# A change to a kernel

A Trainium2 kernel in Tile for eight cores. Each change is traced through the code before it is run; then its result is given, and at the end why.

## The inputs

From the reference program:

~~~python
kernel_name = 'mk_xattn_seq_d1_seqx_r2_9f31bb'
~~~

The reference program's inputs, by name, type and shape, before any split over the cores:

~~~text
x: bfloat16 [16, 512, 512]
ctx_1024: bfloat16 [16, 512, 512]
L0_xattn_wq: bfloat16 [512, 512]
L0_xattn_wk: bfloat16 [512, 512]
L0_xattn_wv: bfloat16 [512, 512]
L0_xattn_bq: bfloat16 [512]
L0_xattn_bk: bfloat16 [512]
L0_xattn_bv: bfloat16 [512]
L0_xattn_wo: bfloat16 [512, 512]
L0_xattn_bo: bfloat16 [512]
L0_xattn_ln1_g: bfloat16 [512]
L0_xattn_ln1_b: bfloat16 [512]
L0_xattn_ln2_g: bfloat16 [512]
L0_xattn_ln2_b: bfloat16 [512]
L0_xattn_w1: bfloat16 [512, 2048]
L0_xattn_b1: bfloat16 [2048]
L0_xattn_w2: bfloat16 [2048, 512]
L0_xattn_b2: bfloat16 [512]
~~~

## The kernel

This version passes the check below.

~~~python
from contextlib import ExitStack
import ml_dtypes
import numpy as np
import concourse.bass as bass
import concourse.tile as tile
from concourse import mybir
from concourse.libnrt import PhysicalAddress, get_dma_mask_from_physical
from concourse.replica_groups import logical_to_physical_core_id
BF = mybir.dt.bfloat16
F32 = mybir.dt.float32
ACT = mybir.ActivationFunctionType
ALU = mybir.AluOpType
W = "L0_xattn_"
B, S, D, H, HD, FF = 2, 512, 512, 16, 32, 2048
NEG = -1e30
EPS = 1e-5
SCALE = 1.0 / 32.0 ** 0.5
def input_shard_spec():
    s = (("core_a", "core_b", "hbm"), None, None)
    return {"x": s, "ctx_1024": s}
def _tables():
    p = np.arange(128)
    t = np.zeros((128, 4 * 128 + 512), np.float32)
    t[:, 0:128] = np.eye(128)
    for r in range(4):
        t[32 * r, 128:256] = -1.0
        t[32 * r, 256:384] = -1.0
        for i in range(26):
            d = p - 5 * i
            t[32 * r + 1 + i, 128:256] = np.where(d < 0, 0.0, 2.0 ** (25.0 * np.clip(d, 0, 5)))
            t[:, 384 + 32 * r + 1 + i] = np.where((d >= 0) & (d < 5), -(2.0 ** (-25.0 * np.clip(d, 0, 4) - 10)), 0.0)
    t[:, 512:1024] = np.where(np.arange(512)[None, :] <= p[:, None] + 384, 0.0, NEG)
    return t.astype(ml_dtypes.bfloat16)
def _send_all(tc, every, mine, store):
    n = len(mine)
    with tc.collective(replica_groups=[list(range(8))], shared_outs=[e[:] for e in every], sems=n) as cc:
        for arm in tc.SwitchCoreId([mybir.EngineType.Pool, mybir.EngineType.SP], n=128):
            rank = arm.logical % 8
            base = arm.logical - rank
            dst = logical_to_physical_core_id(base, arm.node_id_4)
            pa = PhysicalAddress.from_phys(dst, node_id=arm.node_id_4)
            if rank == 0:
                cc.wait_entry_barrier(synchronizes=[e[:] for e in every])
                cnt = 0
                for r in range(1, 8):
                    src = logical_to_physical_core_id(base + r, arm.node_id_4)
                    cnt += get_dma_mask_from_physical(src, dst).bit_count()
                for i in range(n):
                    cc.wait_inc(cc.sems[i], cnt, acquire=[every[i][:]])
                    store(i)
            else:
                mask = get_dma_mask_from_physical(int(arm) % 128, dst)
                for i in range(n):
                    cc.remote_dma(every[i][:, rank - 1, :], mine[i][:], remote_sem=cc.sems[i],
                                  pid=pa.pnc, routing_id=pa.rid, dma_engine_mask=mask)
def kernel(tc, ins, outs):
    nc = tc.nc
    out = outs[0]
    x_in, c_in = ins["x"], ins["ctx_1024"]
    w = lambda n: ins[W + n]
    P = 128
    with ExitStack() as st:
        def pool(name, bufs=1, **kw):
            return st.enter_context(tc.tile_pool(name=name, bufs=bufs, **kw))
        const = pool("const")
        wts = pool("wts")
        work = pool("work", 2)
        ps_att = pool("ps_att", 2, space=bass.MemoryType.PSUM)
        ps_mm = pool("ps_mm", 2, space=bass.MemoryType.PSUM)
        ps_pv = pool("ps_pv", 1, space=bass.MemoryType.PSUM)
        ps_tr = pool("ps_tr", 1, space=bass.MemoryType.PSUM)
        mine = [const.tile([P, D], BF, name=f"mine{i}") for i in range(8)]
        x2 = [[const.tile([P, D], F32, name=f"x2_{b}_{t}") for t in range(4)] for b in range(B)]
        early = st.enter_context(ExitStack())
        acts = early.enter_context(tc.tile_pool(name="acts", bufs=1))
        ppool = early.enter_context(tc.tile_pool(name="probs", bufs=2))
        ctx_t, x_t = [], []
        for b in range(B):
            ctx_t.append(acts.tile([P, 4, D], BF, name=f"ctx{b}"))
            x_t.append(acts.tile([P, 4, D], BF, name=f"xin{b}"))
        tok = lambda ap, b: ap[b].rearrange("(t p) d -> p t d", p=P)
        wk_t = acts.tile([P, 4, D], BF, name="wk")
        wq_t = acts.tile([P, 4, D], BF, name="wq")
        wv_t = acts.tile([P, 4, D], BF, name="wv")
        wo_t = wts.tile([P, 4, D], BF, name="wo")
        w1_t = wts.tile([P, 4, FF], BF, name="w1")
        w2_t = wts.tile([P, 16, D], BF, name="w2")
        kxn = lambda ap: ap.rearrange("(k p) n -> p k n", p=P)
        nc.sync.dma_start(out=ctx_t[0][:], in_=tok(c_in, 0))
        nc.sync.dma_start(out=x_t[0][:], in_=tok(x_in, 0))
        nc.sync.dma_start(out=wk_t[:], in_=kxn(w("wk")))
        nc.sync.dma_start(out=wq_t[:], in_=kxn(w("wq")))
        vecs = const.tile([40, P], BF, name="vecs")
        row = 0
        for n, r in (("bq", 4), ("bk", 4), ("ln1_g", 4), ("ln1_b", 4), ("ln2_g", 4), ("ln2_b", 4), ("b1", 16)):
            nc.scalar.dma_start(out=vecs[row:row + r, :], in_=w(n).rearrange("(r p) -> r p", p=P))
            row += r
        nc.sync.dma_start(out=wv_t[:], in_=kxn(w("wv")))
        bvb = const.tile([P, D], BF, name="bvb")
        bob = const.tile([P, D], BF, name="bob")
        b2b = const.tile([P, D], BF, name="b2b")
        nc.sync.dma_start(out=bvb[:], in_=w("bv")[:].partition_broadcast(P))
        nc.sync.dma_start(out=ctx_t[1][:], in_=tok(c_in, 1))
        nc.sync.dma_start(out=x_t[1][:], in_=tok(x_in, 1))
        nc.sync.dma_start(out=wo_t[:], in_=kxn(w("wo")))
        nc.sync.dma_start(out=bob[:], in_=w("bo")[:].partition_broadcast(P))
        nc.sync.dma_start(out=b2b[:], in_=w("b2")[:].partition_broadcast(P))
        nc.sync.dma_start(out=w1_t[:], in_=kxn(w("w1")))
        nc.sync.dma_start(out=w2_t[:], in_=kxn(w("w2")))
        tab = nc.inline_tensor(_tables(), name="attn_tables")
        consts = const.tile([P, 4 * P + 512], BF, name="consts")
        nc.gpsimd.dma_start(out=consts[:], in_=tab[:])
        ident, umask, negsel = (consts[:, i * P:(i + 1) * P] for i in range(3))
        vcols = consts[:, 3 * P:4 * P]
        cmask = consts[:, 4 * P:4 * P + 512]
        mhalf = const.tile([P, 4], F32, name="mhalf")
        nc.gpsimd.memset(mhalf[:], -0.5)
        mx = [const.tile([P, 4, P], BF, name=f"mx{i}") for i in range(2)]
        for t in mx:
            for q in range(4):
                nc.vector.tensor_copy(t[:, q, :], vcols)
        vps = ps_tr.tile([P, 1024], BF, name="tr")
        nc.tensor.transpose(vps[:, 0:40], vecs[:], ident[0:40, 0:40])
        vec = const.tile([P, 40], F32, name="vec")
        nc.vector.tensor_copy(vec[:], vps[:, 0:40])
        V_BQ, V_BK, V_G1, V_B1, V_G2, V_B2, V_FF = 0, 4, 8, 12, 16, 20, 24
        vcol = lambda base, i: vec[:, base + i:base + i + 1]
        vt = [acts.tile([P, 4, H, HD + 1], BF, name=f"v{b}") for b in range(B)]
        for b in range(B):
            nc.gpsimd.memset(vt[b][:, :, :, HD:HD + 1], 1.0)
        def layernorm(srcs, dsts, eng):
            mv = work.tile([P, 4, 2], F32, name="mv", bufs=3)
            for t in range(4):
                s6 = work.tile([P, 6], F32, name="s6", bufs=4)
                nc.vector.bn_stats(out=s6[:], in_=srcs[t])
                nc.vector.bn_aggr(out=mv[:, t, :], in_=s6[:])
            ve = work.tile([P, 4], F32, name="ve", bufs=3)
            nc.vector.tensor_scalar(out=ve[:], in0=mv[:, :, 1], scalar1=EPS, scalar2=None, op0=ALU.add)
            rstd = work.tile([P, 4], F32, name="rstd", bufs=3)
            nc.gpsimd.tensor_tensor(out=rstd[:], in0=ve[:], in1=mhalf[:], op=ALU.pow)
            nmr = work.tile([P, 4], F32, name="nmr", bufs=3)
            nc.vector.scalar_tensor_tensor(out=nmr[:], in0=mv[:, :, 0], scalar=-1.0, in1=rstd[:],
                                           op0=ALU.mult, op1=ALU.mult)
            for t in range(4):
                eng.tensor_scalar(out=dsts[t], in0=srcs[t], scalar1=rstd[:, t:t + 1], scalar2=nmr[:, t:t + 1],
                                  op0=ALU.mult, op1=ALU.add)
        def transpose512(srcs):
            ps = ps_tr.tile([P, 1024], BF, name="tr")
            for t in range(4):
                nc.tensor.transpose(ps[:, t * P:(t + 1) * P], srcs[t], ident)
            return ps[:, 0:512]
        def affine_evac(dst, src, scale, bias):
            nc.scalar.activation(out=dst, in_=src, func=ACT.Identity, scale=scale, bias=bias)
        def proj_inputs(b):
            ctxT = [acts.tile([P, S], BF, name="ctxT", bufs=5) for _ in range(4)]
            for c in range(4):
                ps = transpose512([ctx_t[b][:, t, c * P:(c + 1) * P] for t in range(4)])
                nc.scalar.copy(out=ctxT[c][:], in_=ps)
            xn = [acts.tile([P, D], BF, name="xn", bufs=5) for _ in range(4)]
            layernorm([x_t[b][:, t, :] for t in range(4)], [t[:] for t in xn], nc.vector if b == 0 else nc.gpsimd)
            xT = [acts.tile([P, S], BF, name="xT", bufs=5) for _ in range(4)]
            for c in range(4):
                ps = transpose512([xn[t][:, c * P:(c + 1) * P] for t in range(4)])
                affine_evac(xT[c][:], ps, vcol(V_G1, c), vcol(V_B1, c))
            for t in range(4):
                nc.gpsimd.tensor_tensor(out=x2[b][t][:], in0=x_t[b][:, t, :], in1=bob[:], op=ALU.add)
            return ctxT, xT
        def proj_qk(wt, srcT, c, bias, name):
            ps = ps_mm.tile([P, 512], F32, name="mm")
            for k in range(4):
                nc.tensor.matmul(ps[:], lhsT=wt[:, k, c * P:(c + 1) * P], rhs=srcT[k][:], start=k == 0, stop=k == 3)
            dst = acts.tile([P, S], BF, name=name, bufs=5)
            nc.scalar.activation(out=dst[:], in_=ps[:], func=ACT.Identity, bias=bias, scale=1.0)
            return dst
        def proj_v(b, ctxT):
            for t in range(4):
                ps = ps_mm.tile([P, 512], F32, name="mm")
                for k in range(4):
                    nc.tensor.matmul(ps[:], lhsT=ctxT[k][:, t * P:(t + 1) * P], rhs=wv_t[:, k, :],
                                     start=k == 0, stop=k == 3)
                nc.vector.tensor_tensor(out=vt[b][:, t, :, 0:HD], in0=ps[:].rearrange("p (h e) -> p h e", h=H),
                                        in1=bvb[:].rearrange("p (h e) -> p h e", h=H), op=ALU.add)
        KOFF = [0, 512, 896, 1152]
        def attn_max(idx, qT, kT):
            m = mx[idx % 2]
            for qt in range(4):
                n = (qt + 1) * P
                for pr in range(2):
                    ps = ps_att.tile([P, 2, 512], F32, name="att")
                    for j in range(2):
                        r = 2 * pr + j
                        nc.tensor.matmul(ps[:, j, 0:n], lhsT=qT[32 * r:32 * r + 32, qt * P:(qt + 1) * P],
                                         rhs=kT[32 * r:32 * r + 32, 0:n], start=True, stop=True)
                    for j in range(2):
                        r = 2 * pr + j
                        junk = acts.tile([P, 512], BF, name="junk", bufs=2)
                        nc.vector.tensor_tensor_reduce(
                            out=junk[:, 0:n], in0=ps[:, j, 0:n], in1=cmask[:, 384 - qt * P:384 - qt * P + n],
                            scale=1.0, scalar=-3e38, op0=ALU.add, op1=ALU.max,
                            accum_out=m[:, qt, 32 * r:32 * r + 1])
            ps = transpose512([m[:, t, :] for t in range(4)])
            mT = acts.tile([P, S], BF, name="mT", bufs=2)
            nc.scalar.copy(out=mT[:], in_=ps)
            return mT
        def attn_probs(qT, kT, mT):
            pt = [ppool.tile([P, 2, 1280], BF, name=f"pt{pr}", bufs=2) for pr in range(2)]
            for kt in range(4):
                n = S - kt * P
                for pr in range(2):
                    ps = ps_att.tile([P, 2, 512], F32, name="att")
                    for j in range(2):
                        r = 2 * pr + j
                        rows = slice(32 * r, 32 * r + 32)
                        nc.tensor.matmul(ps[:, j, 0:n], lhsT=kT[rows, kt * P:(kt + 1) * P],
                                         rhs=qT[rows, kt * P:S], start=True, stop=False)
                    for j in range(2):
                        r = 2 * pr + j
                        rows = slice(32 * r, 32 * r + 32)
                        nc.tensor.matmul(ps[:, j, 0:P], lhsT=umask[rows, :], rhs=mT[rows, kt * P:(kt + 1) * P],
                                         start=False, stop=n == P)
                        if n > P:
                            nc.tensor.matmul(ps[:, j, P:n], lhsT=negsel[rows, :], rhs=mT[rows, (kt + 1) * P:S],
                                             start=False, stop=True)
                    dst = pt[pr][:, :, KOFF[kt]:KOFF[kt] + n]
                    nc.scalar.activation(out=dst, in_=ps[:, :, 0:n], func=ACT.Exp, scale=SCALE)
            return pt
        def attn_pv(b, g, pt, oT):
            osb = [acts.tile([P, P], BF, name="osb", bufs=8) for _ in range(4)]
            for half in range(2):
                ps = ps_pv.tile([P, 2, 4, HD + 1], F32, name="pv")
                for q2 in range(2):
                    qt = 2 * half + q2
                    for r in range(4):
                        for kt in range(qt + 1):
                            o = KOFF[kt] + (qt - kt) * P
                            nc.tensor.matmul(ps[:, q2, r, :], lhsT=pt[r // 2][:, r % 2, o:o + P],
                                             rhs=vt[b][:, kt, 4 * g + r, :], start=kt == 0, stop=kt == qt)
                rec = work.tile([P, 2, 4], F32, name="rec", bufs=4)
                nc.vector.reciprocal(out=rec[:], in_=ps[:, :, :, HD])
                for q2 in range(2):
                    nc.vector.tensor_tensor(
                        out=osb[2 * half + q2][:].rearrange("p (h e) -> p h e", h=4),
                        in0=ps[:, q2, :, 0:HD], in1=rec[:, q2, :].unsqueeze(2).to_broadcast([P, 4, HD]),
                        op=ALU.mult)
            ps = transpose512([o[:] for o in osb])
            nc.scalar.copy(out=oT[g][:], in_=ps)
        def out_proj(b, oT):
            for t in range(4):
                ps = ps_mm.tile([P, 512], F32, name="mm")
                for g in range(4):
                    nc.tensor.matmul(ps[:], lhsT=oT[g][:, t * P:(t + 1) * P], rhs=wo_t[:, g, :],
                                     start=g == 0, stop=g == 3)
                nc.vector.tensor_tensor(out=x2[b][t][:], in0=ps[:], in1=x2[b][t][:], op=ALU.add)
            h = [work.tile([P, D], BF, name="h", bufs=4) for _ in range(4)]
            layernorm([t[:] for t in x2[b]], [t[:] for t in h], nc.gpsimd)
            hT = [work.tile([P, S], BF, name="hT", bufs=8) for _ in range(4)]
            for c in range(4):
                ps = transpose512([h[t][:, c * P:(c + 1) * P] for t in range(4)])
                affine_evac(hT[c][:], ps, vcol(V_G2, c), vcol(V_B2, c))
            for t in range(4):
                nc.gpsimd.tensor_tensor(out=x2[b][t][:], in0=x2[b][t][:], in1=b2b[:], op=ALU.add)
            return hT
        def ffn(b, hT, after):
            gt = []
            for f in range(16):
                ps = ps_mm.tile([P, 512], F32, name="mm")
                for c in range(4):
                    nc.tensor.matmul(ps[:], lhsT=w1_t[:, c, f * P:(f + 1) * P], rhs=hT[c][:],
                                     start=c == 0, stop=c == 3)
                gf = work.tile([P, S], BF, name="gf", bufs=18)
                nc.scalar.activation(out=gf[:], in_=ps[:], func=ACT.Gelu, bias=vcol(V_FF, f), scale=1.0)
                gt.append(gf)
            for t in range(4):
                ps = ps_mm.tile([P, 512], F32, name="mm")
                for f in range(16):
                    nc.tensor.matmul(ps[:], lhsT=gt[f][:, t * P:(t + 1) * P], rhs=w2_t[:, f, :],
                                     start=f == 0, stop=f == 15)
                nc.vector.tensor_tensor(out=mine[b * 4 + t][:], in0=ps[:], in1=x2[b][t][:], op=ALU.add)
        hTs = []
        for b in range(B):
            ctxT, xT = proj_inputs(b)
            oT = [work.tile([P, S], BF, name="oT", bufs=8) for _ in range(4)]
            kq = []
            for g in range(4):
                kT = proj_qk(wk_t, ctxT, g, vcol(V_BK, g), "kT")
                qT = proj_qk(wq_t, xT, g, vcol(V_BQ, g), "qT")
                mT = attn_max(4 * b + g, qT, kT)
                if g == 0:
                    proj_v(b, ctxT)
                pt = attn_probs(qT, kT, mT)
                attn_pv(b, g, pt, oT)
            hTs.append(out_proj(b, oT))
        early.close()
        land = pool("land", reuse_waits="tile")
        every = [land.tile([P, 7, D], BF, name=f"every{i}") for i in range(8)]
        for b in range(B):
            ffn(b, hTs[b], None)
        ov = out.rearrange("(r b) (t p) d -> b t p r d", b=B, p=P)
        def store(i):
            o = ov[i // 4, i % 4]
            nc.sync.dma_start(out=o[:, 0:1, :], in_=mine[i][:].unsqueeze(1))
            nc.sync.dma_start(out=o[:, 1:8, :], in_=every[i][:])
        _send_all(tc, every, mine, store)
~~~

## The check

Each version is built for the chip and then run in the instruction-level simulator with its race detector on. The run must end, and the outputs must be finite and agree with the reference within bounds. A version can fail by a data race, a semaphore race, a deadlock, NaN or inf, wrong values, a read of memory that it has not written, or a refusal by the build. The simulator fills memory that was never written with NaN and refuses most reads of bytes that still belong to an earlier tile. Tile gives a tile its slot at its first write; tiles of one tag take their slots in the order in which the code first writes them, while other ready work may be reordered; a deadlock over slots is found when the kernel is built. The race detector takes semaphore waits and drains, with what follows from them, as order. Queue order serves between TensorE's matmuls and transposes, except in the row-tile case below; on another engine it does not order a compute instruction's write after an earlier compute instruction's read, whatever the distance. It also counts as data races, when nothing orders them, two engines on one PSUM bank and 32-partition quadrant, reads included; two matmuls from different row tiles of one tiling mode into one bank and quadrant; and two Pool instructions in which different Q7 cores both read or both write the same 16 partitions, the cores being counted from each operand's start partition. A wait on an engine's compute instruction covers its earlier compute instructions. Most reads of SBUF or PSUM bytes last written under another tensor's name are refused, padding included.

## Change 1, to the kernel above

~~~diff
--- before.py
+++ after.py
@@ -1,3 +1,4 @@
+from collections import deque
 from contextlib import ExitStack
 import ml_dtypes
 import numpy as np
@@ -15,21 +16,27 @@
 NEG = -1e30
 EPS = 1e-5
 SCALE = 1.0 / 32.0 ** 0.5
+SHIFT = 416.0
+SUM_LO, SUM_HI = 1e-33, 1e36
 def input_shard_spec():
     s = (("core_a", "core_b", "hbm"), None, None)
     return {"x": s, "ctx_1024": s}
 def _tables():
     p = np.arange(128)
-    t = np.zeros((128, 4 * 128 + 512), np.float32)
+    t = np.zeros((128, 5 * 128 + 512), np.float32)
     t[:, 0:128] = np.eye(128)
     for r in range(4):
-        t[32 * r, 128:256] = -1.0
-        t[32 * r, 256:384] = -1.0
+        for c in (128, 256):
+            t[32 * r, c:c + 128] = -1.0
+            t[32 * r + 27, c:c + 128] = SHIFT
+        t[:, 384 + 32 * r + 27] = 1.0
         for i in range(26):
             d = p - 5 * i
             t[32 * r + 1 + i, 128:256] = np.where(d < 0, 0.0, 2.0 ** (25.0 * np.clip(d, 0, 5)))
-            t[:, 384 + 32 * r + 1 + i] = np.where((d >= 0) & (d < 5), -(2.0 ** (-25.0 * np.clip(d, 0, 4) - 10)), 0.0)
-    t[:, 512:1024] = np.where(np.arange(512)[None, :] <= p[:, None] + 384, 0.0, NEG)
+            v = np.where((d >= 0) & (d < 5), -(2.0 ** (-25.0 * np.clip(d, 0, 4) - 10)), 0.0)
+            t[:, 384 + 32 * r + 1 + i] = v
+            t[32 * r + 1 + i, 512:640] = v
+    t[:, 640:1152] = np.where(np.arange(512)[None, :] <= p[:, None] + 384, 0.0, NEG)
     return t.astype(ml_dtypes.bfloat16)
 def _send_all(tc, every, mine, store):
     n = len(mine)
@@ -59,47 +66,47 @@
     x_in, c_in = ins["x"], ins["ctx_1024"]
     w = lambda n: ins[W + n]
     P = 128
+    PE, ACTE, DVE = mybir.EngineType.PE, mybir.EngineType.Activation, mybir.EngineType.DVE
     with ExitStack() as st:
         def pool(name, bufs=1, **kw):
             return st.enter_context(tc.tile_pool(name=name, bufs=bufs, **kw))
         const = pool("const")
-        wts = pool("wts")
         work = pool("work", 2)
-        ps_att = pool("ps_att", 2, space=bass.MemoryType.PSUM)
+        ps_att = pool("ps_att", 1, space=bass.MemoryType.PSUM)
         ps_mm = pool("ps_mm", 2, space=bass.MemoryType.PSUM)
         ps_pv = pool("ps_pv", 1, space=bass.MemoryType.PSUM)
         ps_tr = pool("ps_tr", 1, space=bass.MemoryType.PSUM)
         mine = [const.tile([P, D], BF, name=f"mine{i}") for i in range(8)]
         x2 = [[const.tile([P, D], F32, name=f"x2_{b}_{t}") for t in range(4)] for b in range(B)]
-        early = st.enter_context(ExitStack())
-        acts = early.enter_context(tc.tile_pool(name="acts", bufs=1))
-        ppool = early.enter_context(tc.tile_pool(name="probs", bufs=2))
-        ctx_t, x_t = [], []
-        for b in range(B):
-            ctx_t.append(acts.tile([P, 4, D], BF, name=f"ctx{b}"))
-            x_t.append(acts.tile([P, 4, D], BF, name=f"xin{b}"))
+        wo_t = const.tile([P, 4, D], BF, name="wo")
+        w1_t = const.tile([P, 4, FF], BF, name="w1")
+        w2_t = const.tile([P, 16, D], BF, name="w2")
+        attn_st = st.enter_context(ExitStack())
+        ap_ = attn_st.enter_context(tc.tile_pool(name="attn", bufs=1))
+        raw_st = attn_st.enter_context(ExitStack())
+        raw = raw_st.enter_context(tc.tile_pool(name="raw", bufs=1, side="right"))
         tok = lambda ap, b: ap[b].rearrange("(t p) d -> p t d", p=P)
-        wk_t = acts.tile([P, 4, D], BF, name="wk")
-        wq_t = acts.tile([P, 4, D], BF, name="wq")
-        wv_t = acts.tile([P, 4, D], BF, name="wv")
-        wo_t = wts.tile([P, 4, D], BF, name="wo")
-        w1_t = wts.tile([P, 4, FF], BF, name="w1")
-        w2_t = wts.tile([P, 16, D], BF, name="w2")
         kxn = lambda ap: ap.rearrange("(k p) n -> p k n", p=P)
-        nc.sync.dma_start(out=ctx_t[0][:], in_=tok(c_in, 0))
-        nc.sync.dma_start(out=x_t[0][:], in_=tok(x_in, 0))
-        nc.sync.dma_start(out=wk_t[:], in_=kxn(w("wk")))
-        nc.sync.dma_start(out=wq_t[:], in_=kxn(w("wq")))
+        ctx_t = [raw.tile([P, 4, D], BF, name=f"ctx{b}") for b in range(B)]
+        x_t = [raw.tile([P, 4, D], BF, name=f"xin{b}") for b in range(B)]
+        wk_t, wq_t, wv_t = (raw.tile([P, 4, D], BF, name=n) for n in ("wk", "wq", "wv"))
+        consts = const.tile([P, 5 * P + 512], BF, name="consts")
         vecs = const.tile([40, P], BF, name="vecs")
-        row = 0
-        for n, r in (("bq", 4), ("bk", 4), ("ln1_g", 4), ("ln1_b", 4), ("ln2_g", 4), ("ln2_b", 4), ("b1", 16)):
-            nc.scalar.dma_start(out=vecs[row:row + r, :], in_=w(n).rearrange("(r p) -> r p", p=P))
-            row += r
-        nc.sync.dma_start(out=wv_t[:], in_=kxn(w("wv")))
-        bvb = const.tile([P, D], BF, name="bvb")
         bob = const.tile([P, D], BF, name="bob")
         b2b = const.tile([P, D], BF, name="b2b")
-        nc.sync.dma_start(out=bvb[:], in_=w("bv")[:].partition_broadcast(P))
+        tab = nc.inline_tensor(_tables(), name="attn_tables")
+        nc.scalar.dma_start(out=consts[:, 0:P], in_=tab[:, 0:P])
+        for h in range(2):
+            nc.sync.dma_start(out=x_t[0][:, 2 * h:2 * h + 2, :], in_=tok(x_in, 0)[:, 2 * h:2 * h + 2, :])
+            nc.scalar.dma_start(out=ctx_t[0][:, 2 * h:2 * h + 2, :], in_=tok(c_in, 0)[:, 2 * h:2 * h + 2, :])
+        nc.sync.dma_start(out=wk_t[:], in_=kxn(w("wk")))
+        row = 0
+        for n, r in (("bq", 4), ("bv", 4), ("ln1_g", 4), ("ln1_b", 4), ("ln2_g", 4), ("ln2_b", 4), ("b1", 16)):
+            nc.gpsimd.dma_start(out=vecs[row:row + r, :], in_=w(n).rearrange("(r p) -> r p", p=P))
+            row += r
+        nc.sync.dma_start(out=wq_t[:], in_=kxn(w("wq")))
+        nc.sync.dma_start(out=consts[:, P:], in_=tab[:, P:])
+        nc.sync.dma_start(out=wv_t[:], in_=kxn(w("wv")))
         nc.sync.dma_start(out=ctx_t[1][:], in_=tok(c_in, 1))
         nc.sync.dma_start(out=x_t[1][:], in_=tok(x_in, 1))
         nc.sync.dma_start(out=wo_t[:], in_=kxn(w("wo")))
@@ -107,194 +114,346 @@
         nc.sync.dma_start(out=b2b[:], in_=w("b2")[:].partition_broadcast(P))
         nc.sync.dma_start(out=w1_t[:], in_=kxn(w("w1")))
         nc.sync.dma_start(out=w2_t[:], in_=kxn(w("w2")))
-        tab = nc.inline_tensor(_tables(), name="attn_tables")
-        consts = const.tile([P, 4 * P + 512], BF, name="consts")
-        nc.gpsimd.dma_start(out=consts[:], in_=tab[:])
-        ident, umask, negsel = (consts[:, i * P:(i + 1) * P] for i in range(3))
-        vcols = consts[:, 3 * P:4 * P]
-        cmask = consts[:, 4 * P:4 * P + 512]
+        ident, umask, negsel, vcols, vT = (consts[:, i * P:(i + 1) * P] for i in range(5))
+        cmask = consts[:, 5 * P:5 * P + 512]
         mhalf = const.tile([P, 4], F32, name="mhalf")
         nc.gpsimd.memset(mhalf[:], -0.5)
-        mx = [const.tile([P, 4, P], BF, name=f"mx{i}") for i in range(2)]
-        for t in mx:
-            for q in range(4):
-                nc.vector.tensor_copy(t[:, q, :], vcols)
-        vps = ps_tr.tile([P, 1024], BF, name="tr")
-        nc.tensor.transpose(vps[:, 0:40], vecs[:], ident[0:40, 0:40])
-        vec = const.tile([P, 40], F32, name="vec")
-        nc.vector.tensor_copy(vec[:], vps[:, 0:40])
-        V_BQ, V_BK, V_G1, V_B1, V_G2, V_B2, V_FF = 0, 4, 8, 12, 16, 20, 24
-        vcol = lambda base, i: vec[:, base + i:base + i + 1]
-        vt = [acts.tile([P, 4, H, HD + 1], BF, name=f"v{b}") for b in range(B)]
+        negc = const.tile([P, 1], F32, name="negc")
+        nc.gpsimd.memset(negc[:], -SHIFT * SCALE)
+        ones = const.tile([P, 1], BF, name="ones")
+        nc.gpsimd.memset(ones[:], 1.0)
+        vt = [ap_.tile([P, 4, H, HD + 1], BF, name=f"v{b}") for b in range(B)]
         for b in range(B):
             nc.gpsimd.memset(vt[b][:, :, :, HD:HD + 1], 1.0)
-        def layernorm(srcs, dsts, eng):
-            mv = work.tile([P, 4, 2], F32, name="mv", bufs=3)
-            for t in range(4):
-                s6 = work.tile([P, 6], F32, name="s6", bufs=4)
-                nc.vector.bn_stats(out=s6[:], in_=srcs[t])
-                nc.vector.bn_aggr(out=mv[:, t, :], in_=s6[:])
-            ve = work.tile([P, 4], F32, name="ve", bufs=3)
-            nc.vector.tensor_scalar(out=ve[:], in0=mv[:, :, 1], scalar1=EPS, scalar2=None, op0=ALU.add)
-            rstd = work.tile([P, 4], F32, name="rstd", bufs=3)
-            nc.gpsimd.tensor_tensor(out=rstd[:], in0=ve[:], in1=mhalf[:], op=ALU.pow)
-            nmr = work.tile([P, 4], F32, name="nmr", bufs=3)
-            nc.vector.scalar_tensor_tensor(out=nmr[:], in0=mv[:, :, 0], scalar=-1.0, in1=rstd[:],
-                                           op0=ALU.mult, op1=ALU.mult)
-            for t in range(4):
-                eng.tensor_scalar(out=dsts[t], in0=srcs[t], scalar1=rstd[:, t:t + 1], scalar2=nmr[:, t:t + 1],
-                                  op0=ALU.mult, op1=ALU.add)
-        def transpose512(srcs):
-            ps = ps_tr.tile([P, 1024], BF, name="tr")
-            for t in range(4):
-                nc.tensor.transpose(ps[:, t * P:(t + 1) * P], srcs[t], ident)
-            return ps[:, 0:512]
-        def affine_evac(dst, src, scale, bias):
-            nc.scalar.activation(out=dst, in_=src, func=ACT.Identity, scale=scale, bias=bias)
-        def proj_inputs(b):
-            ctxT = [acts.tile([P, S], BF, name="ctxT", bufs=5) for _ in range(4)]
-            for c in range(4):
-                ps = transpose512([ctx_t[b][:, t, c * P:(c + 1) * P] for t in range(4)])
-                nc.scalar.copy(out=ctxT[c][:], in_=ps)
-            xn = [acts.tile([P, D], BF, name="xn", bufs=5) for _ in range(4)]
-            layernorm([x_t[b][:, t, :] for t in range(4)], [t[:] for t in xn], nc.vector if b == 0 else nc.gpsimd)
-            xT = [acts.tile([P, S], BF, name="xT", bufs=5) for _ in range(4)]
-            for c in range(4):
-                ps = transpose512([xn[t][:, c * P:(c + 1) * P] for t in range(4)])
-                affine_evac(xT[c][:], ps, vcol(V_G1, c), vcol(V_B1, c))
+        mx = [const.tile([P, P], BF, name=f"mx{i}") for i in range(2)]
+        mxs = ap_.tile([P, 4, P], BF, name="mxs")
+        vec = const.tile([P, 40], F32, name="vec")
+        V_BQ, V_BV, V_G1, V_B1, V_G2, V_B2, V_FF = 0, 4, 8, 12, 16, 20, 24
+        vcol = lambda base, i: vec[:, base + i:base + i + 1]
+        recs = [const.tile([P, 8, 8], F32, name=f"recs{b}") for b in range(B)]
+        kT = [[ap_.tile([P, S], BF, name=f"kT{b}{g}") for g in range(4)] for b in range(B)]
+        qT = [[ap_.tile([P, S], BF, name=f"qT{b}{g}") for g in range(4)] for b in range(B)]
+        oT = [[const.tile([P, S], BF, name=f"oT{b}{g}") for g in range(4)] for b in range(B)]
+        def ln_tile(src, dst, key, eng):
+            s6 = work.tile([P, 6], F32, name="s6", bufs=4)
+            mv = work.tile([P, 2], F32, name="mv", bufs=4)
+            nc.vector.bn_stats(out=s6[:], in_=src)
+            nc.vector.bn_aggr(out=mv[:], in_=s6[:])
+            rstd = work.tile([P, 1], F32, name="rstd", bufs=4)
+            nc.vector.tensor_scalar(out=rstd[:], in0=mv[:, 1:2], scalar1=EPS, scalar2=None, op0=ALU.add)
+            nc.gpsimd.tensor_tensor(out=rstd[:], in0=rstd[:], in1=mhalf[:, 0:1], op=ALU.pow)
+            eng.tensor_scalar(out=dst, in0=src, scalar1=mv[:, 0:1], scalar2=rstd[:], op0=ALU.subtract, op1=ALU.mult)
+        def transpose4(srcs, ps_pool, tag):
+            ps = ps_pool.tile([P, 1024], BF, name=tag)
+            for t, s in enumerate(srcs):
+                nc.tensor.transpose(ps[:, t * P:(t + 1) * P], s, ident)
+            return ps[:, 0:len(srcs) * P]
+        def affine(eng, dst, src, scale, bias):
+            if eng is nc.scalar:
+                nc.scalar.activation(out=dst, in_=src, func=ACT.Identity, scale=scale, bias=bias)
+            else:
+                eng.tensor_scalar(out=dst, in0=src, scalar1=scale, scalar2=bias, op0=ALU.mult, op1=ALU.add)
+        def copy(eng, dst, src):
+            if eng is nc.scalar:
+                nc.scalar.copy(out=dst, in_=src)
+            else:
+                eng.tensor_copy(out=dst, in_=src)
+        ctxT = [[raw.tile([P, S], BF, name=f"ctxT{c}", bufs=2) for c in range(4)] for b in range(B)]
+        xT = [[raw.tile([P, S], BF, name=f"xT{c}", bufs=2) for c in range(4)] for b in range(B)]
+        xn = [[raw.tile([P, D], BF, name=f"xn{t}", bufs=1) for t in range(4)] for b in range(B)]
+        spare = [(ps_tr, "tr"), (ps_mm, "mm"), (ps_pv, "pv"), (ps_mm, "mm")]
+        def tr_ctx(b, c, where, eng):
+            ps = transpose4([ctx_t[b][:, t, c * P:(c + 1) * P] for t in range(4)], *where)
+            copy(eng, ctxT[b][c][:], ps)
+        def ln_x(b, eng):
+            for t in range(4):
+                ln_tile(x_t[b][:, t, :], xn[b][t][:], "x", eng)
             for t in range(4):
                 nc.gpsimd.tensor_tensor(out=x2[b][t][:], in0=x_t[b][:, t, :], in1=bob[:], op=ALU.add)
-            return ctxT, xT
-        def proj_qk(wt, srcT, c, bias, name):
+        def tr_x(b, c, where, eng):
+            ps = transpose4([xn[b][t][:, c * P:(c + 1) * P] for t in range(4)], *where)
+            affine(eng, xT[b][c][:], ps, vcol(V_G1, c), vcol(V_B1, c))
+        def gemm(lhs, rhs, n=4):
             ps = ps_mm.tile([P, 512], F32, name="mm")
-            for k in range(4):
-                nc.tensor.matmul(ps[:], lhsT=wt[:, k, c * P:(c + 1) * P], rhs=srcT[k][:], start=k == 0, stop=k == 3)
-            dst = acts.tile([P, S], BF, name=name, bufs=5)
-            nc.scalar.activation(out=dst[:], in_=ps[:], func=ACT.Identity, bias=bias, scale=1.0)
-            return dst
-        def proj_v(b, ctxT):
-            for t in range(4):
-                ps = ps_mm.tile([P, 512], F32, name="mm")
-                for k in range(4):
-                    nc.tensor.matmul(ps[:], lhsT=ctxT[k][:, t * P:(t + 1) * P], rhs=wv_t[:, k, :],
-                                     start=k == 0, stop=k == 3)
-                nc.vector.tensor_tensor(out=vt[b][:, t, :, 0:HD], in0=ps[:].rearrange("p (h e) -> p h e", h=H),
-                                        in1=bvb[:].rearrange("p (h e) -> p h e", h=H), op=ALU.add)
-        KOFF = [0, 512, 896, 1152]
-        def attn_max(idx, qT, kT):
-            m = mx[idx % 2]
+            for k in range(n):
+                nc.tensor.matmul(ps[:], lhsT=lhs(k), rhs=rhs(k), start=k == 0, stop=k == n - 1)
+            return ps
+        def proj_k(b, g):
+            ps = gemm(lambda k: wk_t[:, k, g * P:(g + 1) * P], lambda k: ctxT[b][k][:])
+            jk = work.tile([P, P], BF, name="jk")
+            km = work.tile([P, 1], F32, name="km")
+            nc.vector.tensor_scalar(out=jk[:], in0=ps[:, 0:P], scalar1=-1.0 / P, scalar2=0.0, op0=ALU.mult, op1=ALU.add,
+                                    accum_out=km[:])
+            nc.vector.tensor_scalar(out=kT[b][g][:], in0=ps[:], scalar1=km[:], scalar2=None, op0=ALU.add)
+        def proj_q(b, g):
+            ps = gemm(lambda k: wq_t[:, k, g * P:(g + 1) * P], lambda k: xT[b][k][:])
+            nc.scalar.activation(out=qT[b][g][:], in_=ps[:], func=ACT.Identity, bias=vcol(V_BQ, g), scale=1.0)
+        def proj_v(b, t):
+            ps = gemm(lambda k: ctxT[b][k][:, t * P:(t + 1) * P], lambda k: wv_t[:, k, :])
+            nc.vector.tensor_copy(out=vt[b][:, t, :, 0:HD], in_=ps[:].rearrange("p (h e) -> p h e", h=H))
+        rows = [slice(32 * r, 32 * r + 32) for r in range(4)]
+        N_OF = [512, 384, 256, 128]
+        def scores(ps, off, b, g, kt):
+            for r in range(4):
+                nc.tensor.matmul(ps[:, r, off:off + N_OF[kt]], lhsT=kT[b][g][rows[r], kt * P:(kt + 1) * P],
+                                 rhs=qT[b][g][rows[r], kt * P:S], start=True, stop=False)
+        def first_scores(ps, off, b, g):
+            for r in range(4):
+                nc.tensor.matmul(ps[:, r, off:off + P], lhsT=qT[b][g][rows[r], 0:P], rhs=kT[b][g][rows[r], 0:P],
+                                 start=True, stop=True)
+            for r in range(4):
+                jm = work.tile([P, P], BF, name="jm")
+                nc.vector.tensor_tensor_reduce(out=jm[:], in0=ps[:, r, off:off + P], in1=cmask[:, 384:512], scale=1.0,
+                                               scalar=-3e38, op0=ALU.add, op1=ALU.max,
+                                               accum_out=mx[g % 2][:, 32 * r:32 * r + 1])
+        def wall(ps, off, rhs, stop=True):
+            for r in range(4):
+                nc.tensor.matmul(ps[:, r, off:off + P], lhsT=umask[rows[r], :], rhs=rhs[rows[r], :],
+                                 start=False, stop=stop)
+        def expo(ps, n, name, bufs=2):
+            pt = ap_.tile([P, 4, n], BF, name=name, bufs=bufs)
+            nc.scalar.activation(out=pt[:], in_=ps[:, :, 0:n], func=ACT.Exp, scale=SCALE, bias=negc[:])
+            return pt
+        quads = [(b, g) for b in range(B) for g in range(4)]
+        pts = [[None] * 3 for _ in quads]
+        mTs = [None] * 8
+        osb = [None] * 8
+        def max_T(G):
+            ps = transpose4([mx[G % 2][:]], ps_tr, "tr")
+            mTs[G] = work.tile([P, P], BF, name="mT")
+            nc.vector.tensor_copy(out=mTs[G][:], in_=ps)
+        def sec_first(G):
+            ps = ps_att.tile([P, 4, 512], F32, name="att")
+            first_scores(ps, 0, *quads[G])
+        def sec_a(G):
+            ps = ps_att.tile([P, 4, 512], F32, name="att")
+            scores(ps, 0, *quads[G], 0)
+            wall(ps, 0, mTs[G])
+            pts[G][0] = expo(ps, 512, "ptA")
+        def sec_b(G):
+            ps = ps_att.tile([P, 4, 512], F32, name="att")
+            scores(ps, 0, *quads[G], 1)
+            wall(ps, 0, vT)
+            if G + 1 < 8:
+                first_scores(ps, 384, *quads[G + 1])
+            pts[G][1] = expo(ps, 384, "ptB")
+        def sec_c(G):
+            ps = ps_att.tile([P, 4, 512], F32, name="att")
+            scores(ps, 0, *quads[G], 2)
+            wall(ps, 0, vT)
+            scores(ps, 256, *quads[G], 3)
+            wall(ps, 256, vT)
+            pts[G][2] = expo(ps, 384, "ptC")
+        def pt_block(p, r, qt, kt):
+            if kt < 2:
+                return p[kt][:, r, (qt - kt) * P:(qt - kt + 1) * P]
+            return p[2][:, r, (qt - 2) * P:(qt - 1) * P] if kt == 2 else p[2][:, r, 256:384]
+        def pv(b, g, p, ob, half, rec):
+            ps = ps_pv.tile([P, 2, 4, HD + 1], F32, name="pv")
+            for q2 in range(2):
+                qt = 2 * half + q2
+                for r in range(4):
+                    for kt in range(qt + 1):
+                        nc.tensor.matmul(ps[:, q2, r, :], lhsT=pt_block(p, r, qt, kt), rhs=vt[b][:, kt, 4 * g + r, :],
+                                         start=kt == 0, stop=kt == qt)
+            pv_ = ps[:].rearrange("p a b e -> p (a b) e")
+            nc.vector.reciprocal(out=rec, in_=pv_[:, :, HD])
+            nc.vector.tensor_tensor(out=ob[:, 2 * half:2 * half + 2, :].rearrange("p a (h e) -> p (a h) e", h=4),
+                                    in0=pv_[:, :, 0:HD], in1=rec.unsqueeze(2).to_broadcast([P, 8, HD]), op=ALU.mult)
+        def do_pv(G, half):
+            b, g = quads[G]
+            if half == 0:
+                osb[G] = ap_.tile([P, 4, P], BF, name="osb", bufs=2)
+            pv(b, g, pts[G], osb[G], half, recs[b][:, 2 * g + half, :])
+        def out_T(b, g, ob):
+            ps = transpose4([ob[:, t, :] for t in range(4)], ps_tr, "tr")
+            nc.vector.tensor_scalar(out=oT[b][g][:], in0=ps, scalar1=vcol(V_BV, g), scalar2=None, op0=ALU.add)
+        def do_out_T(G):
+            out_T(*quads[G], osb[G])
+        def exact_quad(b, g):
             for qt in range(4):
                 n = (qt + 1) * P
-                for pr in range(2):
-                    ps = ps_att.tile([P, 2, 512], F32, name="att")
-                    for j in range(2):
-                        r = 2 * pr + j
-                        nc.tensor.matmul(ps[:, j, 0:n], lhsT=qT[32 * r:32 * r + 32, qt * P:(qt + 1) * P],
-                                         rhs=kT[32 * r:32 * r + 32, 0:n], start=True, stop=True)
-                    for j in range(2):
-                        r = 2 * pr + j
-                        junk = acts.tile([P, 512], BF, name="junk", bufs=2)
-                        nc.vector.tensor_tensor_reduce(
-                            out=junk[:, 0:n], in0=ps[:, j, 0:n], in1=cmask[:, 384 - qt * P:384 - qt * P + n],
-                            scale=1.0, scalar=-3e38, op0=ALU.add, op1=ALU.max,
-                            accum_out=m[:, qt, 32 * r:32 * r + 1])
-            ps = transpose512([m[:, t, :] for t in range(4)])
-            mT = acts.tile([P, S], BF, name="mT", bufs=2)
-            nc.scalar.copy(out=mT[:], in_=ps)
-            return mT
-        def attn_probs(qT, kT, mT):
-            pt = [ppool.tile([P, 2, 1280], BF, name=f"pt{pr}", bufs=2) for pr in range(2)]
-            for kt in range(4):
-                n = S - kt * P
-                for pr in range(2):
-                    ps = ps_att.tile([P, 2, 512], F32, name="att")
-                    for j in range(2):
-                        r = 2 * pr + j
-                        rows = slice(32 * r, 32 * r + 32)
-                        nc.tensor.matmul(ps[:, j, 0:n], lhsT=kT[rows, kt * P:(kt + 1) * P],
-                                         rhs=qT[rows, kt * P:S], start=True, stop=False)
-                    for j in range(2):
-                        r = 2 * pr + j
-                        rows = slice(32 * r, 32 * r + 32)
-                        nc.tensor.matmul(ps[:, j, 0:P], lhsT=umask[rows, :], rhs=mT[rows, kt * P:(kt + 1) * P],
-                                         start=False, stop=n == P)
-                        if n > P:
-                            nc.tensor.matmul(ps[:, j, P:n], lhsT=negsel[rows, :], rhs=mT[rows, (kt + 1) * P:S],
-                                             start=False, stop=True)
-                    dst = pt[pr][:, :, KOFF[kt]:KOFF[kt] + n]
-                    nc.scalar.activation(out=dst, in_=ps[:, :, 0:n], func=ACT.Exp, scale=SCALE)
-            return pt
-        def attn_pv(b, g, pt, oT):
-            osb = [acts.tile([P, P], BF, name="osb", bufs=8) for _ in range(4)]
+                ps = ps_att.tile([P, 4, 512], F32, name="att")
+                for r in range(4):
+                    nc.tensor.matmul(ps[:, r, 0:n], lhsT=qT[b][g][rows[r], qt * P:(qt + 1) * P],
+                                     rhs=kT[b][g][rows[r], 0:n], start=True, stop=True)
+                for r in range(4):
+                    jl = work.tile([P, 512], BF, name="jl", bufs=1)
+                    nc.vector.tensor_tensor_reduce(
+                        out=jl[:, 0:n], in0=ps[:, r, 0:n], in1=cmask[:, 384 - qt * P:384 - qt * P + n],
+                        scale=1.0, scalar=-3e38, op0=ALU.add, op1=ALU.max, accum_out=mxs[:, qt, 32 * r:32 * r + 1])
+            mT = work.tile([P, S], BF, name="mTs", bufs=1)
+            nc.vector.tensor_copy(out=mT[:], in_=transpose4([mxs[:, t, :] for t in range(4)], ps_tr, "tr"))
+            p = []
+            for kts in ((0,), (1,), (2, 3)):
+                ps = ps_att.tile([P, 4, 512], F32, name="att")
+                off = 0
+                for kt in kts:
+                    scores(ps, off, b, g, kt)
+                    wall(ps, off, mT[:, kt * P:(kt + 1) * P], stop=kt == 3)
+                    if kt < 3:
+                        for r in range(4):
+                            nc.tensor.matmul(ps[:, r, off + P:off + N_OF[kt]], lhsT=negsel[rows[r], :],
+                                             rhs=mT[rows[r], (kt + 1) * P:S], start=False, stop=True)
+                    off += N_OF[kt]
+                p.append(expo(ps, off, "px" + "ABC"[kts[0]], 1))
+            ob = ap_.tile([P, 4, P], BF, name="obx", bufs=1)
             for half in range(2):
-                ps = ps_pv.tile([P, 2, 4, HD + 1], F32, name="pv")
-                for q2 in range(2):
-                    qt = 2 * half + q2
-                    for r in range(4):
-                        for kt in range(qt + 1):
-                            o = KOFF[kt] + (qt - kt) * P
-                            nc.tensor.matmul(ps[:, q2, r, :], lhsT=pt[r // 2][:, r % 2, o:o + P],
-                                             rhs=vt[b][:, kt, 4 * g + r, :], start=kt == 0, stop=kt == qt)
-                rec = work.tile([P, 2, 4], F32, name="rec", bufs=4)
-                nc.vector.reciprocal(out=rec[:], in_=ps[:, :, :, HD])
-                for q2 in range(2):
-                    nc.vector.tensor_tensor(
-                        out=osb[2 * half + q2][:].rearrange("p (h e) -> p h e", h=4),
-                        in0=ps[:, q2, :, 0:HD], in1=rec[:, q2, :].unsqueeze(2).to_broadcast([P, 4, HD]),
-                        op=ALU.mult)
-            ps = transpose512([o[:] for o in osb])
-            nc.scalar.copy(out=oT[g][:], in_=ps)
-        def out_proj(b, oT):
-            for t in range(4):
-                ps = ps_mm.tile([P, 512], F32, name="mm")
+                rec = work.tile([P, 8], F32, name="rec")
+                pv(b, g, p, ob, half, rec[:])
+            out_T(b, g, ob)
+        def flag(b):
+            r = recs[b][:].rearrange("p a b -> p (a b)")
+            t1 = work.tile([P, 64], F32, name="t1", bufs=1)
+            t2 = work.tile([P, 64], F32, name="t2", bufs=1)
+            bad = work.tile([P, 1], BF, name="bad", bufs=1)
+            nc.vector.tensor_scalar(out=t1[:], in0=r, scalar1=1.0 / SUM_HI, scalar2=None, op0=ALU.is_lt)
+            nc.vector.scalar_tensor_tensor(out=t2[:], in0=r, scalar=1.0 / SUM_LO, in1=t1[:], op0=ALU.is_gt, op1=ALU.add,
+                                           accum_out=bad[:])
+            ps = ps_tr.tile([P, 512], F32, name="tr")
+            nc.tensor.matmul(ps[0:1, 0:1], lhsT=bad[:], rhs=ones[:], start=True, stop=True)
+            fl = work.tile([1, 1], mybir.dt.int32, name="fl")
+            nc.vector.tensor_copy(fl[:], ps[0:1, 0:1])
+            return fl
+        def fallback(b, fl):
+            v = nc.values_load(fl[0:1, 0:1], engines=[PE, ACTE, DVE], min_val=0, max_val=128 * 64)
+            with tc.If(v != 0, preferred_fallthrough_block=False, name=f"exact{b}"):
                 for g in range(4):
-                    nc.tensor.matmul(ps[:], lhsT=oT[g][:, t * P:(t + 1) * P], rhs=wo_t[:, g, :],
-                                     start=g == 0, stop=g == 3)
-                nc.vector.tensor_tensor(out=x2[b][t][:], in0=ps[:], in1=x2[b][t][:], op=ALU.add)
-            h = [work.tile([P, D], BF, name="h", bufs=4) for _ in range(4)]
-            layernorm([t[:] for t in x2[b]], [t[:] for t in h], nc.gpsimd)
-            hT = [work.tile([P, S], BF, name="hT", bufs=8) for _ in range(4)]
-            for c in range(4):
-                ps = transpose512([h[t][:, c * P:(c + 1) * P] for t in range(4)])
-                affine_evac(hT[c][:], ps, vcol(V_G2, c), vcol(V_B2, c))
-            for t in range(4):
-                nc.gpsimd.tensor_tensor(out=x2[b][t][:], in0=x2[b][t][:], in1=b2b[:], op=ALU.add)
-            return hT
-        def ffn(b, hT, after):
-            gt = []
+                    exact_quad(b, g)
+        hT = [[const.tile([P, S], BF, name=f"hT{c}", bufs=1) for c in range(4)] for b in range(B)]
+        hn = [None, None]
+        def out_proj(b, t):
+            if t == 0:
+                hn[b] = [work.tile([P, D], BF, name="h", bufs=4) for _ in range(4)]
+            ps = gemm(lambda g: oT[b][g][:, t * P:(t + 1) * P], lambda g: wo_t[:, g, :])
+            nc.vector.tensor_tensor(out=x2[b][t][:], in0=ps[:], in1=x2[b][t][:], op=ALU.add)
+            ln_tile(x2[b][t][:], hn[b][t][:], "h", nc.vector if t % 2 else nc.gpsimd)
+            nc.gpsimd.tensor_tensor(out=x2[b][t][:], in0=x2[b][t][:], in1=b2b[:], op=ALU.add)
+        def tr_h(b, c, where, eng):
+            ps = transpose4([hn[b][t][:, c * P:(c + 1) * P] for t in range(4)], *where)
+            affine(eng, hT[b][c][:], ps, vcol(V_G2, c), vcol(V_B2, c))
+        gts = [[None] * 16 for _ in range(B)]
+        def ffn1(b, f):
+            ps = gemm(lambda c: w1_t[:, c, f * P:(f + 1) * P], lambda c: hT[b][c][:])
+            gf = late.tile([P, S], BF, name="gf", bufs=20)
+            nc.scalar.activation(out=gf[:], in_=ps[:], func=ACT.Gelu, bias=vcol(V_FF, f), scale=1.0)
+            gts[b][f] = gf
+        acc = {}
+        def ffn2(b, t, part):
+            if part == 0:
+                acc[b, t] = ps_mm.tile([P, 512], F32, name="mm")
+            ps = acc[b, t]
+            for f in range(4 * part, 4 * part + 4):
+                nc.tensor.matmul(ps[:], lhsT=gts[b][f][:, t * P:(t + 1) * P], rhs=w2_t[:, f, :],
+                                 start=f == 0, stop=f == 15)
+            if part == 3:
+                nc.vector.tensor_tensor(out=mine[b * 4 + t][:], in0=ps[:], in1=x2[b][t][:], op=ALU.add)
+        fill = deque()
+        done = set()
+        def put(key, fn, *a):
+            fill.append((key, fn, a))
+        def pump(n):
+            for _ in range(min(n, len(fill))):
+                key, fn, a = fill.popleft()
+                fn(*a)
+                done.add(key)
+        def ensure(key):
+            while key not in done:
+                pump(1)
+        with tc.manual_schedule(engines={PE}):
+            ln_x(0, nc.vector)
+            for c in range(4):
+                tr_ctx(0, c, spare[c], nc.scalar)
+            vps = ps_tr.tile([P, 1024], BF, name="tr")
+            nc.tensor.transpose(vps[:, 0:40], vecs[:], ident[0:40, 0:40])
+            nc.scalar.copy(out=vec[:], in_=vps[:, 0:40])
+            for t in mx:
+                nc.vector.tensor_copy(t[:], vcols)
+            for q in range(4):
+                nc.gpsimd.tensor_copy(mxs[:, q, :], vcols)
+            proj_k(0, 0)
+            for c in range(4):
+                tr_x(0, c, spare[c], nc.scalar)
+            proj_q(0, 0)
+            proj_k(0, 1)
+            sec_first(0)
+            proj_q(0, 1)
+            max_T(0)
+            proj_v(0, 0)
+            for t in range(1, 4):
+                put(f"v0{t}", proj_v, 0, t)
+            for g in (2, 3):
+                put(f"k0{g}", proj_k, 0, g)
+                put(f"q0{g}", proj_q, 0, g)
+            ln_x(1, nc.gpsimd)
+            for c in range(4):
+                put(f"c{c}", tr_ctx, 1, c, spare[0], nc.vector)
+            for c in range(4):
+                put(f"x{c}", tr_x, 1, c, spare[0], nc.scalar)
+            for g in range(4):
+                put(f"k1{g}", proj_k, 1, g)
+                put(f"q1{g}", proj_q, 1, g)
+            for t in range(4):
+                put(f"v1{t}", proj_v, 1, t)
+            def quad(G, n):
+                b, g = quads[G]
+                sec_a(G)
+                if G:
+                    do_pv(G - 1, 1)
+                pump(n)
+                if G < 7:
+                    ensure("q%d%d" % quads[G + 1]) if G else None
+                sec_b(G)
+                if G:
+                    do_out_T(G - 1)
+                pump(n)
+                sec_c(G)
+                if G < 7:
+                    max_T(G + 1)
+                if g == 0:
+                    ensure(f"v{b}3")
+                do_pv(G, 0)
+                pump(n)
+            for G in range(4):
+                quad(G, 1)
+            ensure("q10")
+            quad(4, 1)
+            fl = flag(0)
+            pump(3)
+            fallback(0, fl)
+            for t in range(4):
+                out_proj(0, t)
+            pump(100)
+            raw_st.close()
+            late = st.enter_context(tc.tile_pool(name="late", bufs=1, side="right", reuse_waits="tile"))
+            for c in range(4):
+                tr_h(0, c, spare[c % 2], nc.scalar)
             for f in range(16):
-                ps = ps_mm.tile([P, 512], F32, name="mm")
-                for c in range(4):
-                    nc.tensor.matmul(ps[:], lhsT=w1_t[:, c, f * P:(f + 1) * P], rhs=hT[c][:],
-                                     start=c == 0, stop=c == 3)
-                gf = work.tile([P, S], BF, name="gf", bufs=18)
-                nc.scalar.activation(out=gf[:], in_=ps[:], func=ACT.Gelu, bias=vcol(V_FF, f), scale=1.0)
-                gt.append(gf)
-            for t in range(4):
-                ps = ps_mm.tile([P, 512], F32, name="mm")
-                for f in range(16):
-                    nc.tensor.matmul(ps[:], lhsT=gt[f][:, t * P:(t + 1) * P], rhs=w2_t[:, f, :],
-                                     start=f == 0, stop=f == 15)
-                nc.vector.tensor_tensor(out=mine[b * 4 + t][:], in0=ps[:], in1=x2[b][t][:], op=ALU.add)
-        hTs = []
-        for b in range(B):
-            ctxT, xT = proj_inputs(b)
-            oT = [work.tile([P, S], BF, name="oT", bufs=8) for _ in range(4)]
-            kq = []
-            for g in range(4):
-                kT = proj_qk(wk_t, ctxT, g, vcol(V_BK, g), "kT")
-                qT = proj_qk(wq_t, xT, g, vcol(V_BQ, g), "qT")
-                mT = attn_max(4 * b + g, qT, kT)
-                if g == 0:
-                    proj_v(b, ctxT)
-                pt = attn_probs(qT, kT, mT)
-                attn_pv(b, g, pt, oT)
-            hTs.append(out_proj(b, oT))
-        early.close()
-        land = pool("land", reuse_waits="tile")
-        every = [land.tile([P, 7, D], BF, name=f"every{i}") for i in range(8)]
-        for b in range(B):
-            ffn(b, hTs[b], None)
+                ffn1(0, f)
+            for t in range(4):
+                for p in range(4):
+                    put(f"f2{t}{p}", ffn2, 0, t, p)
+            for G in range(5, 8):
+                quad(G, 1)
+            do_pv(7, 1)
+            pump(1)
+            do_out_T(7)
+            fl = flag(1)
+            pump(3)
+            fallback(1, fl)
+            for t in range(4):
+                out_proj(1, t)
+            pump(100)
+            attn_st.close()
+            land = st.enter_context(tc.tile_pool(name="land", bufs=1, reuse_waits="tile"))
+            every = [land.tile([P, 7, D], BF, name=f"every{i}") for i in range(8)]
+            for c in range(4):
+                tr_h(1, c, spare[c % 2], nc.scalar)
+            for f in range(16):
+                ffn1(1, f)
+            for t in range(4):
+                for p in range(4):
+                    ffn2(1, t, p)
         ov = out.rearrange("(r b) (t p) d -> b t p r d", b=B, p=P)
         def store(i):
             o = ov[i // 4, i % 4]
~~~

### Trace

1. The hunks in order.
   - Header and tables: `deque`, `SHIFT`, `SUM_LO/HI`; the table grows to 1152 columns, with row 27 and a transposed mask block.
   - Pools: `ps_att` drops to one buffer; `wts`, `acts` and `probs` become `const`, `attn` and a right-side `raw`.
   - Loads: spread over the sync, scalar and gpsimd queues; `bv` replaces `bk`.
   - Helpers: per-tile layernorm, spare PSUM tags, centred keys, value bias moved to `out_T`.
   - Attention: `sec_a/b/c`, a constant shift, `recs`, `flag`, and an exact recompute in `tc.If`.
   - FFN: split into parts; a fill queue under `manual_schedule(engines={PE})`; `late` and `land` pools.

2. PSUM banks. `att` [P,4,512] fp32 is 8 KiB, 4 banks. `mm` is 2 x 2 KiB. `pv` takes 1056 B, or 2 KiB when a [P,1024] bf16 spare uses its tag, so one bank. `tr` is one. The total is 8, which fits exactly.

3. SBUF in bytes.
   - `const`: mine 8192, x2 16384, wo 4096, w1 16384, w2 16384, consts 2304, vecs 256, bob and b2b 2048, mx 512, vec 160, recs 512, oT 8192, hT 4096; about 79.6 thousand.
   - `work`: h 4096, jl and mTs 2048, jk, jm and mT 1536, the rest small; about 9 thousand.
   - `attn`: v 8448, mxs 1024, kT and qT 16384, ptA 8192, ptB and ptC 12288, osb 2048, px 10240, obx 1024; 59648.
   - `raw`: 28672 + 8192 + 8192 + 4096 = 49152.
   - The sum is about 197 thousand bytes against about 212,800, so over 15 thousand remain. Later, `late` (20480) replaces `raw`, and `land` (57344) replaces `attn`. Both fit.

4. Do row tiles meet in a bank? `scores`, `wall` and `first_scores` use rows 32r and write `ps[:, r, ...]`, which is bank r. Row tile r meets only bank r, in the exact path too. No two row tiles share one.

5. Do the start flags lose a partial sum? In `sec_b`, `first_scores(ps, 384, ...)` starts after `wall(ps, 0, vT)` has finished columns 0:384; the clear touches bits, not data, and nothing accumulates there again. In `sec_c`, columns 0:256 are complete before the second start at 256, and `wall(ps, 256, vT)` adds onto bits that start set. In `sec_a`, columns 128:512 get `stop=False`, and `wall(ps, 0, mTs[G])` then gives `stop=True` in the same bank on columns 0:128; for the chip, the PSUM page of the Trainium skill gives `last_mm` no observable effect, and permits a synchronised read of a partial sum.

6. DVE and ACT both read `att` in `sec_b`: the reductions read 384:512 and the Exp reads 0:384 of the same banks. They belong to one tile, and same-bank accesses of two engines within a tensor are serialised. No PE write into that tile follows them.

7. Mask and shift arithmetic. `mT` holds the max in row 32r, the mask in rows 1 to 26, and 1.0 in row 27. `umask` holds -1, powers, and 416. The diagonal block becomes s - max + 416 + mask, and the bias -416·SCALE returns s - max. In `vT`, rows 0 and 27 are zero, so only the mask applies; a masked key gets at most -2^15. Elsewhere the exponent is s·SCALE - 73.5. `negsel` has rows 0 and 27 and the exact path uses it with `mxs`, which holds the same columns. These agree.

8. Can the constant shift underflow? `proj_k` subtracts the mean of the first 128 keys. For a query at 128 or later, the mean score over those keys is about 0, so its maximum is at least about 0 and the sum at least about 1e-32, above `SUM_LO`. Dropping `bk` and subtracting a common key vector changes each query's scores by one constant, which softmax removes. A sum above `SUM_HI` gives a rec below 1/`SUM_HI`; `flag` counts it, and `exact_quad` rewrites all four `oT[b][g]` before `out_proj`. Values stay correct either way.

9. `bv`: rows sum to 1 after normalisation, and `oT` partition p of group g is channel 128g + p, so `vcol(V_BV, g)` is the right column. `vecs` rows 4:8 carry `bv`, and `V_BV` is 4.

10. `flag` reads all 64 columns of `recs[b]`. For b=0, `quad(4)` runs `do_pv(3,1)`, filling index 7; for b=1, `do_pv(7,1)` precedes it. Every byte is written. `bad` is bf16 with `accum_out`; counts stay at most 64 (or 128 if both tests hit, which they cannot), exact in bf16. No printed line shows a builder rule on that accumulator's dtype. The count reaches int32 through PSUM, at most 8192, matching `max_val`.

11. The `tc.If` body uses tensor, vector and scalar only, which are the engines in `values_load`. No Pool or DMA instruction lies inside.

12. The fill queue by hand. Quad 0 pumps v01, v02, then `ensure("v03")`. Quad 1 ensures q02, quad 2 q03, and quad 3 q10, which draws the c, x, k10 and q10 entries in order. Quad 4 ensures q11 before `sec_b` and v13 before `do_pv(4,0)`, emptying the queue. Keys exist in each case, and K precedes Q.

13. Does a held `mm` accumulator deadlock? Quads 5 to 7 pump 9 parts, then 1, then 3: 13 parts, so `acc[0,3]` is open during `out_proj(1, t)`. Each gemm there needs one `mm` slot. Slots come from a free pool, so the four gemms take the other slot in turn, each released by the DVE add. `pump(100)` then ends the accumulator. During quads 5 to 7 no other `mm` user is queued. The cycle does not form.

14. Other slots. `ptA` of G needs `ptA` of G-2, released by `do_pv(G-2, 1)` in quad G-1, earlier on PE. `osb` has two buffers and `do_out_T(G-1)` precedes `do_pv(G+1, 0)`. `mx[G % 2]` is transposed by `max_T(G)` before `first_scores` of G+2. `xn` has one buffer and `ln_x(1)` follows all `tr_x(0)`. `gf` has 20 and all `ffn2(0)` parts precede `ffn1(1)`. `hT` and `h` are re-written after the first batch's readers. Each waits only on earlier work.

15. Operands. GpSimd's compute touches SBUF only: memsets, `mxs` copies, pow, adds, layernorm tiles, all from partition 0, so its cores keep their partitions. PSUM evacuations run on vector or scalar. `ident` arrives by its own DMA, and the remaining columns of `consts` by another, each before its readers through the tile's dependencies.

16. Pool reuse. `late` opens after `raw_st.close()` with every raw reader already emitted; `land` opens after `attn_st.close()`, with `reuse_waits="tile"`, and rank 0's entry barrier synchronises `every`. The sides keep the stack order.

17. Forecast: no certain fault emerges. The riskiest new access is the accumulator held across `out_proj(1, t)`, closed by allocation from free slots and by `pump(100)`; the bf16 `accum_out` in `flag` and the handling of the conditional block stay as residual build risks. A pass is expected.

Verdict before the run: it passes the check (chance of passing: 72 in 100).

### Result

The version passed the check.

## Why change 1 passed

A near version deadlocked:

~~~text
concourse.bass_interp.DeadlockException: Deadlock detected!
Tile ptA_1214 (needed by I-1141, BassTileConditionalBlock from kernel.py::320) is waiting for a slot of tag 'ptA' (without tag= or offset=, a tile's tag is its name) of pool 'attn' (bufs=2); only 1 of that tag's slots is held (by ptA_965), but this control-flow block can't start until as many are free as its body uses.
If the tiles on a line above must be live at the same time, raise bufs= for their tag or give some of them another tag.
Core 0, ins I-1815, InstMatmult from kernel.py::179 deadlocked waiting for instruction I-1308, InstTensorScalarPtr from kernel.py::270 to complete in instruction I-1815
[cut]
~~~

From that version to this one:

~~~diff
--- before.py
+++ after.py
@@ -211,6 +211,6 @@
                 nc.tensor.matmul(ps[:, r, off:off + P], lhsT=umask[rows[r], :], rhs=rhs[rows[r], :],
                                  start=False, stop=stop)
-        def expo(ps, n, name):
-            pt = ap_.tile([P, 4, n], BF, name=name, bufs=2)
+        def expo(ps, n, name, bufs=2):
+            pt = ap_.tile([P, 4, n], BF, name=name, bufs=bufs)
             nc.scalar.activation(out=pt[:], in_=ps[:, :, 0:n], func=ACT.Exp, scale=SCALE, bias=negc[:])
             return pt
@@ -297,6 +297,6 @@
                                              rhs=mT[rows[r], (kt + 1) * P:S], start=False, stop=True)
                     off += N_OF[kt]
-                p.append(expo(ps, off, "pt" + "ABC"[kts[0]]))
-            ob = ap_.tile([P, 4, P], BF, name="osb", bufs=2)
+                p.append(expo(ps, off, "px" + "ABC"[kts[0]], 1))
+            ob = ap_.tile([P, 4, P], BF, name="obx", bufs=1)
             for half in range(2):
                 rec = work.tile([P, 8], F32, name="rec")
~~~

The easiest place to break was the conditional recompute in `fallback(0, fl)`. It follows `quad(4, 1)`, whose `sec_a`, `sec_b` and `sec_c` filled the `ptA`, `ptB` and `ptC` tiles that `do_pv(4, 1)` reads only in `quad(5, 1)`. `osb[4]` is likewise still open, since `do_out_T(4)` comes in quad 5.

The rule comes from the message: a control-flow block "can't start until as many are free as its body uses". In the near version `exact_quad` took its tiles from `"pt" + "ABC"[kts[0]]` and `name="osb", bufs=2`. Its four calls allocate four `ptA` tiles through two buffers, so the body claims both. One was held by `ptA_965`, likely quad 4's tile, and that tile's remaining reader comes after the block. Neither could go first.

The passing line is `p.append(expo(ps, off, "px" + "ABC"[kts[0]], 1))`, with `name="obx", bufs=1`. Nothing outside the block uses those tags. The other tags in which it allocates tiles are also unheld: `att`, `tr` and `pv` tiles have their last readers issued before it, and `jl`, `mTs` and `rec` belong to the block. At `fallback(1, fl)` an `mm` accumulator is open, but the body uses no `mm` tile.

On a chip. No chip run of this version is shown, and a pass in the simulator leaves that open.

The trace in hindsight. One detail is false. In step 12 the `c` entries leave by the plain `pump(n)` calls of quads 2 and 3, so `ensure("q10")` draws only the `x`, `k10` and `q10` entries; the order of the work is the same, and the verdict does not turn on it. The recounts hold: 8 PSUM banks, 59648 bytes of `attn`, 49152 of `raw`, 13 parts pumped.

The deciding point was not worked out. Step 11 checked the engines of the `tc.If` body, not its slots; step 14 followed slots outside the block only; step 13 tested the `mm` slot against `out_proj`, not against the block. Step 17 left "the handling of the conditional block" as a residual risk, so the pass rested partly on a guess. The new `px` and `obx` tags appear only in step 3's byte sum.

The result settles two open doubts for the build and simulator: the bf16 `accum_out` in `flag`, and the block's slots. Whether the recompute branch executed is not shown.

To carry over. When a `tc.If` body allocates tiles, count for each tag the slots the body uses against those still held by tiles whose later readers come after the block. Tags used only inside the body avoid that clash.
